# A change to a kernel

A Trainium2 kernel in raw Bass. Each change is traced through the code before it is run; then its result is given, and at the end why.

## The inputs

From the reference program:

~~~python
kernel_name = 'mk_gnn_resnorm_d1_gnn_r32_2a2f4e'
_drawn_inputs = setup_inputs
def setup_inputs(seed: int=0):
    np.random.seed(seed)
    _w = jnp.asarray
    def _rec_inputs():
        import jax
        import jax.numpy as jnp
        _gk = jax.random.key(seed)
        x = -0.000202 + 1 * jax.random.normal(jax.random.fold_in(_gk, 1), (50000, 64), jnp.float32)
        _s = jax.random.randint(jax.random.fold_in(_gk, 2), (25000,), 0, 50000, jnp.int32)
        _d = jax.random.randint(jax.random.fold_in(_gk, 3), (25000,), 0, 50000, jnp.int32)
        _loop = jnp.arange(50000, dtype=jnp.int32)
        src = jnp.concatenate([_s, _d, _loop])
        dst = jnp.concatenate([_d, _s, _loop])
        _o = jnp.argsort(dst, stable=True)
        src = src[_o]
        dst = dst[_o]
        return (x, src, dst)
    x, src, dst = _rec_inputs()
    def _L0_gnn_setup():
        import jax, jax.numpy as jnp
        import numpy as np
        N_NODES = 3125
        N_EDGES = 50000
        D = 64
        def _ngcf_conv(x, W1, W2, src, dst, n_nodes):
            ones = jnp.ones(src.shape[0], dtype=x.dtype)
            deg_out = jnp.clip(jax.ops.segment_sum(ones, src, num_segments=n_nodes), 1.0)
            deg_in = jnp.clip(jax.ops.segment_sum(ones, dst, num_segments=n_nodes), 1.0)
            norm = jax.lax.rsqrt(deg_out[src] * deg_in[dst])
            h_src = x[src]
            h_dst = x[dst]
            msg = (h_src @ W1 + h_src * h_dst @ W2) * norm[:, None]
            agg = jax.ops.segment_sum(msg, dst, num_segments=n_nodes)
            return x @ W1 + agg
        key = jax.random.key(seed)
        ks = jax.random.split(key, 8)
        s = 1.0 / np.sqrt(D)
        return {'x': jax.random.normal(ks[0], (N_NODES, D), dtype=jnp.float32), 'edge_src': jax.random.randint(ks[1], (N_EDGES,), 0, N_NODES, dtype=jnp.int32), 'edge_dst': jax.random.randint(ks[2], (N_EDGES,), 0, N_NODES, dtype=jnp.int32), 'W1_1': jax.random.normal(ks[3], (D, D), dtype=jnp.float32) * s, 'W2_1': jax.random.normal(ks[4], (D, D), dtype=jnp.float32) * s, 'W1_2': jax.random.normal(ks[5], (D, D), dtype=jnp.float32) * s, 'W2_2': jax.random.normal(ks[6], (D, D), dtype=jnp.float32) * s}
    _L0_gnn_all = _L0_gnn_setup()
    _L0_gnn_in = {k: v for k, v in _L0_gnn_all.items() if k in ('W1_1', 'W2_1', 'W1_2', 'W2_2')}
    del _L0_gnn_all
    return {'x': x, 'src': src, 'dst': dst, 'L0_gnn_W1_1': _L0_gnn_in['W1_1'], 'L0_gnn_W2_1': _L0_gnn_in['W2_1'], 'L0_gnn_W1_2': _L0_gnn_in['W1_2'], 'L0_gnn_W2_2': _L0_gnn_in['W2_2']}
def setup_inputs(seed=0):
    import zlib
    import numpy as np
    out = dict(_drawn_inputs(seed))
    spreads = {}
    factors = {}
    for name, (base, spread) in spreads.items():
        noise = np.random.default_rng([zlib.crc32(name.encode()), seed]).standard_normal(out[name].shape)
        drawn = base * np.exp(spread * noise) if base else spread * noise
        out[name] = jnp.asarray(drawn.astype(out[name].dtype))
    for name, factor in factors.items():
        out[name] = (out[name] * factor).astype(out[name].dtype)
    return out
~~~

## The kernel

This version passes the check below. Parts that the changes do not touch are left out, as marked.

~~~python
from contextlib import ExitStack
import numpy as np
import concourse.bass as bass
from concourse import mybir
P = 128
N_NODES, D, N_EDGES = 50000, 64, 100000
EPS = 1e-5
F32 = mybir.dt.float32
I32 = mybir.dt.int32
F16 = mybir.dt.float16
BF16 = mybir.dt.bfloat16
ALU = mybir.AluOpType
ACT = mybir.ActivationFunctionType
AX = mybir.AxisListType
TILES = 392
# ... lines 16 to 22 stand in the diff
LOW = 1024
def band(c):
    return range(max(0, (P * c - REACH) // CAP + 1), min(TILES - 1, (P * c + P - 1) // CAP) + 1)
RUN = 8 * P
EB = RUN // P
EP = -(-N_EDGES // RUN)
RAWS = EP * EB
LAST_RUN = N_EDGES - (EP - 1) * RUN
FULL_RUNS = 96
# ... lines 32 to 42 left out
SPAN = 128
# ... lines 44 to 50 left out
EARLY = 6
EARLY_FRAMES = {0: (0, EARLY)}
assert all(8 * b < FRAME_TILE[f + 1] for f, (_, b) in EARLY_FRAMES.items())
AHEAD = 1
# ... lines 55 to 62 left out
def top(a):
    return a.bitcast(BF16).rearrange("p (d two) -> p d two", two=2)[:, :, 1]
def tops(a):
    return top(a.rearrange("p c d -> p (c d)")).rearrange("p (c d) -> p c d", d=D)
def prepare(nc, x, src, dst, tables, keepers):
    k = keepers
    with ExitStack() as ctx:
        def sb(name, shape, dt=F32):
            return ctx.enter_context(nc.sbuf_tensor("a_" + name, shape, dt))
        def sem(name):
            return k.stack.enter_context(nc.semaphore("a_" + name))
# ... lines 74 to 77 left out
        at = [0, 0, RAWS // 2, 0, 0]
# ... lines 79 to 89 left out
        lane, col, stile, slane, low = (scratch(XH, RUN // 2, F16) for _ in range(5))
# ... lines 91 to 104 left out
        square = row_f[:, 0:TILES]
        lane16 = sb("lane16", [P, 8 * EARLY], F16)
        lane_hot = [hot[1][:, :, 40 + 8 * j:48 + 8 * j] for j in range(2)]
# ... lines 108 to 114 stand in the diff
        made, kept_made, float_made, shifted_made, number_made = (sem(n) for n in ("made", "kept_made", "float_made", "shifted_made", "number_made"))
        base_made, base_up, carry_made, carry_down = sem("base_made"), sem("base_up"), sem("carry_made"), sem("carry_down")
        ints_made, halves_made, turned, copied, rel_made, checked = (sem(n) for n in (
            "ints_made", "halves_made", "turned", "copied", "rel_made", "checked"))
        hots_made, spread_made, piece_placed, slots_taken, nodes_taken, idle_lanes = (sem(n) for n in (
# ... lines 120 to 126 left out
        x_full = x[0:FULL_TILES * P, :].rearrange("(t p) d -> p t d", p=P)
# ... lines 128 to 137 left out
        def sync(sp):
            rows = bass.AP(dst.tensor, 0, [[RUN, FULL_RUNS], [1, RUN + 1]])
# ... lines 140 to 155 left out
            sp.wait_ge(checked, 1)
# ... lines 157 to 163 stand in the diff
                    sp.wait_ge(x_in[q], X_LANDED[q])
                sp.dma_start(table[:, a * ROW:b * ROW], k.xh[:, a:b, :].rearrange("p t d -> p (t d)")).then_inc(table_out, 16)
            sp.wait_ge(w_in, 64)
            sp.wait_ge(zero_out, 32)
# ... lines 168 to 438 left out
            def norms(i):
                a, b = NORM_TILES[i]
                r, q, d = root[:, a:b], square[:, a:b], k.deg[:, a:b]
                dve.wait_ge(root_made, i + 1)
                step(V.reciprocal(r, r))
                step(V.scalar_tensor_tensor(q, r, -0.5, r, ALU.mult, ALU.mult))
                step(V.tensor_tensor(q, q, d, ALU.mult))
                V.scalar_tensor_tensor(k.xh[:, a:b, D], q, 1.5, r, ALU.add, ALU.mult).then_inc(norm_made, 1)
# ... lines 447 to 530 left out
STEPS_A_ROUND = 6
ROUNDS = 7
BATCH = [8] * (STEPS_A_ROUND * (ROUNDS + 1)) + [4, 4, 2]
FIRST = [sum(BATCH[:b]) for b in range(len(BATCH) + 1)]
BATCHES = len(BATCH)
LAST_TILE = [FIRST[b + 1] - REACH // P for b in range(BATCHES - 1)] + [TILES - 1]
GROUP = [(a, b + 1) for a, b in zip([0] + [t + 1 for t in LAST_TILE], LAST_TILE)]
# ... lines 538 to 546 stand in the diff
COUNT_AT[1] = {s: len(COUNT_AT[0]) + n for n, s in enumerate(STEPS_A_ROUND * r + j for r in range(1, ROUNDS + 1) for j in COUNT_STEPS[1])}
COUNT_AT[0][COUNT_FIRST] = len(UNITS) - 1
COUNTS = [[COUNT_AT[l][s] for s in sorted(COUNT_AT[l])] for l in range(2)]
assert all(b - a == 8 for a, b in UNITS[:-1])
END_GROUPS = (GROUPS - 4, GROUPS - 3, GROUPS - 2, GROUPS - 1)
END_TILE = GROUP[END_GROUPS[0]][0]
# ... lines 553 to 558 left out
def batch_of(chunk):
    return max(b for b in range(BATCHES) if FIRST[b] <= chunk)
# ... lines 561 to 570 stand in the diff
        assert list(band(c + later)) == [t + later for t in band(c)]
        assert [g + STEPS_A_ROUND for g in range(GROUPS) if BEGINS[g] == c] == [g for g in range(GROUPS) if BEGINS[g] == c + later]
def layer(nc, l, x, out, tables, flag, keepers):
    k = keepers
    with ExitStack() as ctx:
        def sb(name, shape, dt=F32):
            return ctx.enter_context(nc.sbuf_tensor(f"c{l}_" + name, shape, dt))
        def sem(name):
            return k.stack.enter_context(nc.semaphore(f"c{l}_" + name))
# ... lines 580 to 640 stand in the diff
        b0, b1, b2 = range(BATCHES - 3, BATCHES)
        g0, g1, g2, g3 = END_GROUPS
        assert all(ended(b0 - 1 - i) == [g0 - i] for i in range(5))
        assert ended(b0) == [g1] and ended(b1) == [g2] and ended(b2) == [g3] and len(STEPS) == STEPS_A_ROUND * (ROUNDS + 1)
        def done(eng, s, v):
            if v > 0:
# ... lines 647 to 673 stand in the diff
            def store(g):
                a, b = GROUP[g]
                if l == 1 and g >= g0 - 1:
# ... lines 677 to 690 stand in the diff
                        fetch_end()
# ... lines 692 to 702 stand in the diff
                pool.wait_ge(k.numbers_made, 1)
                pool.wait_ge(k.zero_out, 32)
                pool.wait_ge(k.table_out, 16 * len(NORM_TILES))
            for b in range((BEGUN, 0)[l], BATCHES):
                for i in range(BATCH[b]):
# ... lines 708 to 714 stand in the diff
                pe.wait_ge(k.lanes_hot, b + 1)
# ... lines 716 to 722 left out
            def until(semaphore, first, turn, more):
                pe.wait_ge(semaphore, first if turn is None else turn * more + first)
            def add_up(b, turn=None):
                until(sel_made, b + 1, turn, STEPS_A_ROUND)
# ... lines 727 to 745 stand in the diff
                for i in range(b - a):
                    last = nc.tensor.matmul(k.p_count[:, 0:TILES], hot_l[:, :, i], hot_t[:, i], start=u == COUNTS[0][0] and i == 0,
                                            stop=True, skip_group_check=True)
# ... lines 749 to 758 stand in the diff
                    weights = w_centred[:, :]
                for n in range(wide(g)):
                    last = nc.tensor.matmul(out_bank(g)[:, n, :], uvt[:, g % 2, n, :], weights, start=True, stop=True)
                last.then_inc(multiplied, 1)
# ... lines 763 to 772 left out
            def one_step(s, turn=None):
# ... lines 774 to 788 stand in the diff
            for b in LOOKUPS.values():
# ... lines 790 to 792 left out
            with pe.Fori(0, ROUNDS) as turn:
                for s in range(STEPS_A_ROUND, 2 * STEPS_A_ROUND):
# ... lines 795 to 811 stand in the diff
            def add_own(g):
# ... lines 813 to 816 left out
                last.then_inc(own_made, 1)
# ... lines 818 to 831 stand in the diff
                w = wide(g)
                for h in range(0, w, 4):
                    n = min(4, w - h)
                    last = A(uvt[:, g % 2, h:h + n, :], turn_bank(g, h)[:, 0:n, :], ACT.Copy)
# ... lines 836 to 858 stand in the diff
                done(act, var_made, g)
                A(sq[:, 0:wide(g)], z[:, g % 4, 0:wide(g)], ACT.Square).then_inc(squared, 1)
            def deviate(g):
                act.wait_ge(var_made, g + 1)
# ... lines 863 to 871 stand in the diff
                act.wait_ge(k.zero_out, 32)
            A(lane16[:, :], k.grid[:, 1, BACK:BACK + CHUNKS], ACT.Copy).then_inc(lanes_read, 1)
            if l == 0:
                for b in LOOKUPS.values():
                    act.wait_ge(k.lanes_turned, b + 1)
                    A(lane_hot_t[b - AHEAD], lanes_bank(b), ACT.Copy).then_inc(k.lanes_back, 1)
                act.wait_ge(k.table_out, 16 * len(NORM_TILES))
# ... lines 879 to 929 stand in the diff
                square(g1)
# ... lines 931 to 933 left out
                square(g3)
# ... lines 935 to 941 stand in the diff
# ... lines 942 to 966 left out
            def select(b):
# ... lines 968 to 970 left out
                for i in range(BATCH[b]):
# ... lines 972 to 975 left out
                    if i == BATCH[b] - 1:
# ... lines 977 to 986 stand in the diff
                    if b in LOOKUPS:
                        pick(LOOKUPS[b], i)
# ... lines 989 to 1008 stand in the diff
                done(dve, counted, i)
                dve.wait_ge(lanes_read, 1)
                V.tensor_tensor(hot_l[:, :, 0:n], k.lanes8[:, :, 0:n], lane16[:, c:c + n].unsqueeze(1).to_broadcast([P, P, n]), ALU.is_equal)
                for m in range(n):
                    slot = slice(BACK + c + m, BACK + c + m + 1)
# ... lines 1014 to 1053 stand in the diff
                V.tensor_tensor(uv[:, j, 0:w, 0, :], bank[:, 0:w], h, ALU.add)
                V.tensor_tensor(uv[:, j, 0:w, 1, :], bank[:, 0:w], h, ALU.mult).then_inc(uv_made, 1)
# ... lines 1056 to 1066 left out
            def centre_end(g):
                dve.wait_ge(multiplied, g + 1)
                dve.wait_ge(settled, 3)
                done(dve, y_made, min(g - 3, g0 - 1))
                if g == g3:
# ... lines 1072 to 1082 stand in the diff
                dve.wait_ge(total_made, g + 1)
                V.scalar_tensor_tensor(z[:, j, 0:w], total[:, j, 0:w].unsqueeze(2).to_broadcast([P, w, D]), -1.0 / D, bank,
                                       ALU.mult, ALU.add).then_inc(centred, 1)
# ... lines 1086 to 1120 left out
            if l == 0:
                dve.wait_ge(k.lead_done, 1)
                dve.wait_ge(k.zero_out, 32)
            else:
                V.memset(std[:, :, :], 1.0)
                V.memset(var[:, :, :], 1.0)
# ... lines 1127 to 1141 stand in the diff
                if l == 1:
# ... lines 1143 to 1152 left out
                    norm_of(LOOKUPS[s])
# ... lines 1154 to 1161 stand in the diff
                        centre_weights()
                    if s == VERDICT:
                        verdict()
            def join_up(g):
                join(g)
# ... lines 1167 to 1196 stand in the diff
                vary(g0 - 1)
# ... lines 1198 to 1226 left out
G_DRAM = {"g_table": (N_NODES, D), "g_hidden": (N_NODES, D), "g_sums": (N_NODES + GP, D),
          "g_deg0": (N_NODES + GP, 1), "g_deg1": (N_NODES + GP, 1)}
def general_path(nc, x, src, dst, weights, out, dram, run_if):
    with ExitStack() as ctx:
        def sb(name, shape, dt=F32):
            return ctx.enter_context(nc.sbuf_tensor("g_" + name, shape, dt))
        def sem(name):
            return ctx.enter_context(nc.semaphore("g_" + name))
        ident, before = sb("ident", [GP, GP]), sb("before", [GP, GP])
        spare_i, spare = sb("spare_i", [GP, 1], I32), sb("spare", [GP, 1])
        ones, zero, eps = sb("ones", [GP, 1]), sb("zero", [GP, G_GROUP * D]), sb("eps", [GP, 1])
# ... lines 1238 to 1241 left out
        n_before, first, shifted, to_f = (sb(n, [GP, 1]) for n in ("n_before", "first", "shifted", "to_f"))
        to_i = sb("to_i", [GP, 1], I32)
        rows, total = sb("rows", [GP, D]), sb("total", [GP, D])
        deg, root, norm, newton = (sb(n, [GP, 2, G_TILES]) for n in ("deg", "root", "norm", "newton"))
        xg, sg, yg, zg, sq = (sb(n, [GP, G_GROUP, D]) for n in ("xg", "sg", "yg", "zg", "sq"))
        uv, uvt = sb("uv", [GP, G_GROUP, 2, D]), sb("uvt", [P, G_GROUP, GP])
        mean, var, std, rstd = (sb(n, [GP, G_GROUP]) for n in ("mean", "var", "std", "rstd"))
        res = sb("res", [GP, G_GROUP, D])
        p_row = ctx.enter_context(nc.psum_tensor("g_p_row", [GP, 512], F32))
        p_sum = ctx.enter_context(nc.psum_tensor("g_p_sum", [GP, 512], F32))
        p_turn = [ctx.enter_context(nc.psum_tensor(f"g_p_turn{h}", [P, 512], F32)) for h in range(2)]
        p_out = ctx.enter_context(nc.psum_tensor("g_p_out", [GP, 512], F32))
        made, consts, cleared, w_in = sem("made"), sem("consts"), sem("cleared"), sem("w_in")
        key_in, key_spread, key_turned, same_made = sem("key_in"), sem("key_spread"), sem("key_turned"), sem("same_made")
        gathered, summed, total_made, added = sem("gathered"), sem("summed"), sem("total_made"), sem("added")
        deg_in, deg_made, rooted = sem("deg_in"), sem("deg_made"), sem("rooted")
        group_in, sums_in, uv_made, turned, uvt_made = sem("group_in"), sem("sums_in"), sem("uv_made"), sem("turned"), sem("uvt_made")
        multiplied, act_made, centred, squared = sem("multiplied"), sem("act_made"), sem("centred"), sem("squared")
# ... lines 1260 to 1485 left out
        k.ident, k.ones, k.eps = (keep(n, [P, w], F32, ctx) for n, w in (("ident", P), ("ones", 1), ("eps", 1)))
# ... lines 1487 to 1494 left out
        k.xh = keep("xh", [P, TILES, ROW], F32, ctx)
def in_block(nc, *stages):
    with nc.Block() as block:
# ... lines 1498 to 1510 left out
        def _(act):
# ... lines 1512 to 1514 left out
        def _(dve):
# ... lines 1516 to 1518 left out
def build(nc, x, src, dst, weights, out, dram):
    tables = [dram["table0"], dram["table1"]]
    with ExitStack() as last:
# ... lines 1522 to 1524 left out
        with ExitStack() as ctx:
            k = Kept(keep, ctx, weights)
            k.stack = ctx
            k.w_in, k.zero_out, k.table_out, k.numbers_made, k.lead_done = (
                ctx.enter_context(nc.semaphore("k_" + n)) for n in ("w_in", "zero_out", "table_out", "numbers_made", "lead_done"))
            k.lanes_hot, k.lanes_turned, k.lanes_back, k.degree_met, k.degree_picked, k.found, k.root_found = (
                ctx.enter_context(nc.semaphore("k_" + n)) for n in (
                    "lanes_hot", "lanes_turned", "lanes_back", "degree_met", "degree_picked", "found", "root_found"))
            k.gathered = [ctx.enter_context(nc.semaphore(f"k_gathered{j}")) for j in range(RINGS[0])]
# ... lines 1534 to 1544 left out
def kernel(**inputs):
# ... lines 1546 to 1549 left out
    for name in INPUTS:
        a = np.ascontiguousarray(inputs[name])
        arrays["in_" + name] = a
# ... lines 1553 to 1559 stand in the diff
~~~

## The check

Each version is built for the chip and then run in the instruction-level simulator with its race detector on. The run must end, and the outputs must be finite and agree with the reference within bounds. A version can fail by a data race, a semaphore race, a deadlock, NaN or inf, wrong values, a read of memory that it has not written, or a refusal by the build. The simulator fills memory that was never written with NaN and refuses most reads of bytes that still belong to an earlier tile.

## Change 1, to the kernel above

~~~diff
--- before.py
+++ after.py
@@ -16,7 +16,6 @@
 FULL_TILES = N_NODES // P
 LAST_ROWS = N_NODES - FULL_TILES * P
 ROW = D + 1
-THREE = 3 * D // 2
 CAP = P
 REACH = 4 * P
 CHUNKS = 394
@@ -108,7 +107,7 @@
         lane_hot_t = [hot[2][:, :, 40 + 8 * j:48 + 8 * j] for j in range(2)]
         picks = spread[:, :, :, :, :].rearrange("p j a w r -> p (j a w r)")[:, 0:16 * TILES].rearrange("p (n t) -> p n t", t=TILES)
         root_up, square_up = sb("root_up", [P, 8 * AHEAD]), sb("square_up", [P, 8 * AHEAD])
-        zero, nil = sb("zero", [1, THREE]), sb("nil", [P, 4 * SPAN], F16)
+        zero, nil = sb("zero", [1, ROW]), sb("nil", [P, 4 * SPAN], F16)
         bank = [ctx.enter_context(nc.psum_tensor(f"a_bank{i}", [P, 512], F32)) for i in range(8)]
         padded, num_made, dst_in, src_in = sem("padded"), sem("num_made"), sem("dst_in"), sem("src_in")
         built, consts, w_in, zero_out, table_out = sem("built"), sem("consts"), k.w_in, k.zero_out, k.table_out
@@ -157,7 +156,7 @@
             for i in range(early, len(X_LOADS)):
                 load(i)
             for l in range(2):
-                sp.dma_start(tables[l][0:1, :], zero[0:1, 0:(ROW, THREE)[l]]).then_inc(zero_out, 16)
+                sp.dma_start(tables[l][0:1, :], zero[0:1, 0:(ROW, D)[l]]).then_inc(zero_out, 16)
             for n, (a, b) in enumerate(NORM_TILES):
                 sp.wait_ge(norm_made, n + 1)
                 for q in sorted({X_PART[i] for i, (first, last) in enumerate(X_LOADS) if a < last and first < b}):
@@ -538,9 +537,10 @@
 GROUPS = len(GROUP)
 GN = 8
 RINGS = (8, 3)
-BANKS = 3
+BLOCK = 4
+ST_BANKS = 3
 HALF_BATCH = 4
-COUNT_STEPS = [(0, 3), (0, 1, 2, 3, 4)]
+COUNT_STEPS = [(0, 1, 3, 4), (0, 2, 4)]
 COUNT_FIRST = STEPS_A_ROUND - 1
 UNITS = [(c, min(c + 8, CHUNKS)) for c in range(0, CHUNKS, 8)]
 COUNT_AT = [{s: n for n, s in enumerate(STEPS_A_ROUND * r + j for r in range(1, ROUNDS + 1) for j in COUNT_STEPS[0])}, {}]
@@ -561,10 +561,16 @@
 BEGINS = [CAP * a // P for a, _ in GROUP]
 ENDS = [batch_of(min(CHUNKS - 1, (CAP * (b - 1) + REACH - 1) // P)) for _, b in GROUP]
 GROUP_OF = [g for g, (a, b) in enumerate(GROUP) for _ in range(a, b)]
+def block_of(t):
+    return (t + BLOCK - 1) // BLOCK, (t + BLOCK - 1) % BLOCK
+BLOCKS = block_of(TILES - 1)[0] + 1
+LAST_BLOCK = [block_of(b - 1)[0] for _, b in GROUP]
+GROUP_OF_BLOCK = [min(g for g in range(GROUPS) if LAST_BLOCK[g] >= k) for k in range(BLOCKS)]
 def ended(s):
     return [g for g in range(GROUPS) if ENDS[g] == s]
 assert GROUPS == BATCHES and all(ended(b) == [b] for b in range(BATCHES))
-assert STEPS_A_ROUND % BANKS == STEPS_A_ROUND % RINGS[1] == STEPS_A_ROUND % 2 == 0
+assert 2 * STEPS_A_ROUND % ST_BANKS == STEPS_A_ROUND % RINGS[1] == STEPS_A_ROUND % 2 == 0
+assert all(FIRST[s] + BLOCK - 1 == BLOCK * 2 * s + BLOCK - 1 for s in range(BATCHES - 3)) and sum(-(-n // HALF_BATCH) for n in BATCH) == BLOCKS
 for s in range(STEPS_A_ROUND, STEPS_A_ROUND * ROUNDS):
     later = STEPS_A_ROUND * 8
     for c in range(FIRST[s], FIRST[s + 1]):
@@ -580,61 +586,63 @@
         def ps(name, shape):
             return ctx.enter_context(nc.psum_tensor(f"c{l}_" + name, shape, F32))
         RING = RINGS[l]
-        rows = k.rows if l == 0 else sb("rows", [P, RING, 8, THREE])
+        rows = k.rows if l == 0 else sb("rows", [P, RING, 8, 2 * D])
         sel = sb("sel", [P, 2, 8, 4 * P], BF16)
         hot_l, hot_t, lane16 = sb("hot_l", [P, P, 8], F16), sb("hot_t", [P, 8, TILES], F16), sb("lane16", [P, CHUNKS], F16)
         own = sb("own", [P, 2, GN, D])
         uv, uvt = sb("uv", [P, 2, GN, 2, D]), sb("uvt", [P, 2, GN, P])
-        y = sb("y", [P, 4, GN, (THREE, D)[l]])
-        own_end = sb("own_end", [P, TILES - END_TILE, D])
+        Y_RING = (4, 3)[l]
+        y = sb("y", [P, Y_RING, GN, D])
+        own_tile = (END_TILE, GROUP[END_GROUPS[1]][0])[l]
+        own_end = sb("own_end", [P, TILES - own_tile, D])
+        lo = sb("lo", [P, 2, 8, 2 * D], BF16)
+        st, folder = sb("st", [P, 2, BLOCK * P]), sb("folder", [P, D])
         if l == 0:
-            rest, lo = sb("rest", [P, 2, 8, D]), sb("lo", [P, 2, 8, D], BF16)
-            flat = hot_t[:, :, :].rearrange("p i t -> p (i t)")[:, 0:4 * GN * D].bitcast(F32).rearrange("p (j t d) -> p j t d", j=2, d=D)
+            pairs = sb("pairs", [P, 2, 8, 2, D])
             picks = sb("picks", [P, 2, TILES], F16)
             lane_hot = [sel[:, 1].rearrange("p c w -> p (c w)").bitcast(F16)[:, j * 8 * P:(j + 1) * 8 * P].rearrange("p (l i) -> p l i", i=8)
                         for j in range(4)] + [hot_l]
             lane_hot_t = [a[:, :, :].rearrange("p t d -> p (t d)").bitcast(F16)[:, j * 8 * P:(j + 1) * 8 * P] for a, n in ((own_end, 2), (hot_t, 3)) for j in range(n)]
             root_up, square_up = sb("root_up", [P, 8]), sb("square_up", [P, 8])
-            yr = sb("yr", [P, 2, 8, D])
             checks = sb("checks", [P, 2])
             filled, here = (own_end[:, :, :].rearrange("p t d -> p (t d)")[:, j * 512:j * 512 + n] for j, n in enumerate((CHUNKS, TILES)))
         else:
-            res, z, sq = sb("res", [P, 3, GN, D]), sb("z", [P, 4, GN, D]), sb("sq", [P, GN, D])
+            res, z, sq = sb("res", [P, 2, GN, D]), sb("z", [P, 4, GN, D]), sb("sq", [P, GN, D])
             total, var, std, rstd = (sb(n, [P, 4, GN]) for n in ("total", "var", "std", "rstd"))
             res_end, total_end = sb("res_end", [P, TILES - END_TILE, D]), sb("total_end", [P, TILES - END_TILE])
             w_total, w_centred = sb("w_total", [P, 1]), sb("w_centred", [P, D])
             totals, bad = sb("totals", [1, 4]), sb("bad", [1, 4])
             differs = hot_t[:, 0]
-        p_sum = [ps(f"sum{i}", [P, GN, D]) for i in range(BANKS)]
-        p_out = [ps(f"out{i}", [P, GN, D]) for i in range(2)]
+        p_st = [ps(f"st{i}", [P, BLOCK * P]) for i in range(ST_BANKS)]
+        p_fold, p_out = ps("fold", [P, GN, D]), ps("out", [P, GN, D])
         p_turn = [ps(f"turn{i}", [P, 4, P]) for i in range(2)]
         sel_made, summed, own_made, scaled_made, sums_made, uv_made, turned, uvt_made, multiplied = (sem(n) for n in (
             "sel_made", "summed", "own_made", "scaled_made", "sums_made", "uv_made", "turned", "uvt_made", "multiplied"))
+        st_made, folded, folder_made = sem("st_made"), sem("folded"), sem("folder_made")
         y_made, step_made, own_end_made = sem("y_made"), sem("step_made"), sem("own_end_made")
         hots_made, counted, lanes_read, split = sem("hots_made"), sem("counted"), sem("lanes_read"), sem("split")
+        rest_made = sem("rest_made")
         if l == 0:
-            rows_scaled, rest_made, hidden_made = (sem(n) for n in ("rows_scaled", "rest_made", "hidden_made"))
-            flat_made, high_made = sem("flat_made"), sem("high_made")
+            rows_scaled, hidden_made = sem("rows_scaled"), sem("hidden_made")
         else:
             cleared, z_made, total_made, centred, squared, var_made, std_made, rstd_made = (sem(n) for n in (
                 "cleared", "z_made", "total_made", "centred", "squared", "var_made", "std_made", "rstd_made"))
             tally_made, tallied, tail_out = sem("tally_made"), sem("tallied"), sem("tail_out")
             end_in, end_total, settled, w_made, last_made = (sem(n) for n in ("end_in", "end_total", "settled", "w_made", "last_made"))
         gathered = k.gathered if l == 0 else [sem(f"gathered{j}") for j in range(RING)]
-        stored = [sem(f"stored{j}") for j in range(4)]
+        stored = [sem(f"stored{j}") for j in range(Y_RING)]
         if l == 1:
-            res_in = [sem(f"res_in{j}") for j in range(3)]
+            res_in = [sem(f"res_in{j}") for j in range(2)]
         x_full = x[0:FULL_TILES * P, :].rearrange("(t p) d -> p t d", p=P)
         out_full = out[0:FULL_TILES * P, :].rearrange("(t p) d -> p t d", p=P)
-        def first_and_rest(a):
-            return a.bitcast(BF16)[:, :, 0:D], a[:, :, D // 2:THREE]
-        def halves(a):
-            return a.bitcast(BF16).rearrange("p c (d two) -> p c d two", two=2)
-        def parts(b):
+        def pair(b):
             if l == 0:
-                return tops(yr[:, b % 2]), tops(rest[:, b % 2]), lo[:, b % 2]
-            first, left = first_and_rest(rows[:, b % RING])
-            return first, halves(left)[:, :, :, 1], halves(left)[:, :, :, 0]
+                return pairs[:, b % 2]
+            return rows[:, b % RING].rearrange("p c (q d) -> p c q d", q=2)
+        def high(a, n, q):
+            return a.bitcast(BF16).rearrange("p c q (d two) -> p c q d two", two=2)[:, 0:n, q, :, 1]
+        def weights_of(b, i):
+            return top(pair(b)[:, i].rearrange("p q d -> p (q d)")), lo[:, b % 2, i]
         def sums_of(b):
             return sum(-(-n // HALF_BATCH) for n in BATCH[:b + 1]) if b >= 0 else 0
         STEPS = range(BATCHES - 3)
@@ -647,27 +655,30 @@
                 eng.wait_ge(s, v)
         LOOKUPS = {b - AHEAD: b for b in range(AHEAD, EARLY)} if l == 0 else {}
         def lanes_bank(b):
-            bank = (p_out + p_turn + p_sum[2:])[b - AHEAD]
-            return bank[:, :, :].rearrange("p a c -> p (a c)").bitcast(F16)
+            bank = (p_out, *p_turn, p_fold, p_st[2])[b - AHEAD]
+            return (bank[:, :] if b - AHEAD == 4 else bank[:, :, :].rearrange("p a c -> p (a c)")).bitcast(F16)
         def landed(eng, b):
             eng.wait_ge(gathered[b % RING], 16 * sum(BATCH[b % RING:b + 1:RING]))
         def wide(g):
             return GROUP[g][1] - GROUP[g][0]
         def at_end(a, g):
-            return a[:, GROUP[g][0] - END_TILE:GROUP[g][1] - END_TILE]
+            first = own_tile if a is own_end else END_TILE
+            return a[:, GROUP[g][0] - first:GROUP[g][1] - first]
+        def fold_bank(g):
+            return p_st[g - g2][:, :].rearrange("p (t d) -> p t d", d=D) if g in (g2, g3) else p_fold
         def out_bank(g):
-            return p_sum[(g - 1) % BANKS] if g in (g2, g3) else p_out[g % 2]
+            return fold_bank(g) if g in (g1, g2, g3) else p_out
         def turn_bank(g, n):
             return p_turn[1 if g == g2 else n // 4]
         def sync(sp):
             if l == 1:
                 sp.wait_ge(cleared, 1)
             table1 = tables[1][1:1 + P * TILES, :].rearrange("(p t) d -> p t d", p=P)
-            stores = [0] * 4
+            stores = [0] * Y_RING
             def fetch(g):
                 a, b = GROUP[g]
-                done(sp, z_made, g - 2)
-                sp.dma_start(res[:, g % 3, 0:b - a], x_full[:, a:b, :]).then_inc(res_in[g % 3], 16)
+                done(sp, z_made, g - 1)
+                sp.dma_start(res[:, g % 2, 0:b - a], x_full[:, a:b, :]).then_inc(res_in[g % 2], 16)
             def fetch_end():
                 sp.dma_start(res_end[:, 0:FULL_TILES - END_TILE], x_full[:, END_TILE:FULL_TILES, :]).then_inc(end_in, 16)
                 sp.dma_start(res_end[0:LAST_ROWS, FULL_TILES - END_TILE], x[FULL_TILES * P:N_NODES, :]).then_inc(end_in, 16)
@@ -677,14 +688,12 @@
                     sp.wait_ge(last_made, g - g0 + 2)
                 else:
                     sp.wait_ge(y_made, g + 1)
+                stores[g % Y_RING] += 1
                 if l == 0:
-                    sp.wait_ge(high_made, g + 1)
-                stores[g % 4] += 1
-                if l == 0:
-                    sp.dma_start(table1[:, a:b, :], y[:, g % 4, 0:b - a]).then_inc(stored[g % 4], 16)
+                    sp.dma_start(table1[:, a:b, :], y[:, g % Y_RING, 0:b - a]).then_inc(stored[g % Y_RING], 16)
                     return
                 n = min(b, FULL_TILES) - a
-                sp.dma_start(out_full[:, a:a + n, :], y[:, g % 4, 0:n]).then_inc(stored[g % 4], 16)
+                sp.dma_start(out_full[:, a:a + n, :], y[:, g % Y_RING, 0:n]).then_inc(stored[g % Y_RING], 16)
             for s in STEPS:
                 if l == 1:
                     if s == min(SETTLE_AT) - 8:
@@ -692,11 +701,11 @@
                     for g in ended(s):
                         if g < g0:
                             fetch(g)
-                for g in ended(s - 4 - l):
+                for g in ended(s - 4):
                     store(g)
-            for g in range(g0 - 3 - l, GROUPS):
+            for g in range(g0 - 3, GROUPS):
                 store(g)
-            for j in range(4):
+            for j in range(Y_RING):
                 sp.wait_ge(stored[j], 16 * stores[j])
         def gpsimd(pool):
             if l == 0:
@@ -708,7 +717,7 @@
                     c = FIRST[b] + i
                     if i % HALF_BATCH == 0:
                         done(pool, summed, sums_of(b - RING) - 1 + i // HALF_BATCH)
-                    nc.gpsimd.indirect_dma_start(out=rows[:, b % RING, i], out_offset=None, in_=tables[l],
+                    nc.gpsimd.indirect_dma_start(out=rows[:, b % RING, i, 0:(ROW, D)[l]], out_offset=None, in_=tables[l],
                                                  in_offset=bass.IndirectOffsetOnAxis(ap=k.row_i[:, c:c + 1], axis=0)).then_inc(gathered[b % RING], 16)
         def tensor(pe):
             def turn_lanes(b):
@@ -727,19 +736,33 @@
                 until(split, b + 1, turn, STEPS_A_ROUND)
                 for i in range(BATCH[b]):
                     c = FIRST[b] + i
-                    for g in range(GROUPS):
-                        if BEGINS[g] == c and g >= BANKS:
-                            until(uv_made, g - BANKS + 1, turn, STEPS_A_ROUND)
-                    for n, t in enumerate(band(c)):
-                        g = GROUP_OF[t]
-                        first = c == BEGINS[g] and t == GROUP[g][0]
-                        for q, part in enumerate(parts(b)):
-                            last = nc.tensor.matmul(p_sum[g % BANKS][:, t - GROUP[g][0], :], sel[:, b % 2, i, n * P:(n + 1) * P], part[:, i],
-                                                    start=first and q == 0, stop=q == 2, skip_group_check=True)
+                    tiles = list(band(c))
+                    blocks = sorted({block_of(t)[0] for t in tiles})
+                    opened = block_of(c)[0] if c < TILES and block_of(c)[1] == 0 or c == 0 else None
+                    if opened is not None and opened >= ST_BANKS:
+                        until(st_made, opened - ST_BANKS + 1, turn, 2 * STEPS_A_ROUND)
+                    if opened == 2 and l == 0:
+                        pe.wait_ge(k.lanes_back, EARLY)
+                    for q, part in enumerate(weights_of(b, i)):
+                        for m in blocks:
+                            in_block = [t for t in tiles if block_of(t)[0] == m]
+                            n, at, w = in_block[0] - tiles[0], block_of(in_block[0])[1], len(in_block)
+                            last = nc.tensor.matmul(p_st[m % ST_BANKS][:, at * P:(at + w) * P], part, sel[:, b % 2, i, n * P:(n + w) * P],
+                                                    start=m == opened and q == 0, stop=q == 1, skip_group_check=True)
                     if i == BATCH[b] - 1 or i % HALF_BATCH == HALF_BATCH - 1:
                         last.then_inc(summed, 1)
                     if b in LOOKUPS and i < 3:
                         meet(LOOKUPS[b], 5 + i)
+            def fold(g, turn=None):
+                until(st_made, LAST_BLOCK[g] + 1, turn, 2 * STEPS_A_ROUND)
+                if g == 0:
+                    pe.wait_ge(folder_made, 1)
+                elif g not in (g2, g3):
+                    until(uv_made, g, turn, STEPS_A_ROUND)
+                for n, t in enumerate(range(*GROUP[g])):
+                    m, at = block_of(t)
+                    last = nc.tensor.matmul(fold_bank(g)[:, n, :], st[:, m % 2, at * P:(at + 1) * P], folder[:, :], start=True, stop=True)
+                last.then_inc(folded, 1)
             def count(u, turn=None):
                 a, b = UNITS[u]
                 until(hots_made, COUNTS[l].index(u) + 1, turn, len(COUNT_STEPS[l]))
@@ -749,10 +772,8 @@
                 last.then_inc(counted, 1)
             def multiply(g, turn=None):
                 until(uvt_made, g + 1, turn, STEPS_A_ROUND)
-                if g in (g2, g3):
-                    pe.wait_ge(uv_made, g)
-                elif g >= 2:
-                    until(y_made if l == 0 else centred, g - 1, turn, STEPS_A_ROUND)
+                if g and g not in (g1, g2, g3):
+                    until(y_made if l == 0 else centred, g, turn, STEPS_A_ROUND)
                 weights = k.wcat[:, l, :]
                 if l == 1 and g in END_GROUPS:
                     pe.wait_ge(w_made, 1)
@@ -774,15 +795,17 @@
                 if s in LOOKUPS:
                     for i in range(5):
                         meet(LOOKUPS[s], i)
-                if s == 1 and l == 0:
-                    pe.wait_ge(k.lanes_back, EARLY)
+                for g in ended(s - 1):
+                    fold(g, turn)
                 add_up(s, turn)
+                if s - 1 in COUNT_AT[l] and s - 1 != COUNT_FIRST:
+                    count(COUNT_AT[l][s - 1], turn)
+                for g in ended(s - 2):
+                    multiply(g, turn)
                 for g in ended(s - 1):
                     turn_over(g, turn)
-                for g in ended(s - 2):
-                    multiply(g, turn)
-                if s in COUNT_AT[l]:
-                    count(COUNT_AT[l][s], turn)
+                if s == COUNT_FIRST and l == 0:
+                    count(COUNT_AT[l][s])
             if l == 0:
                 pe.wait_ge(k.lead_done, 1)
                 pe.wait_ge(k.w_in, 64)
@@ -795,17 +818,21 @@
                     one_step(s, turn)
             if l == 1:
                 tally()
+            fold(g0)
             add_up(b0)
             multiply(g0 - 1)
             turn_over(g0)
+            fold(g1)
             add_up(b1)
             add_up(b2)
+            multiply(g0)
             turn_over(g1)
-            multiply(g0)
+            fold(g2)
+            fold(g3)
+            multiply(g1)
             turn_over(g2)
-            multiply(g1)
+            multiply(g2)
             turn_over(g3)
-            multiply(g2)
             multiply(g3)
         def scalar(act):
             A = nc.scalar.activation
@@ -818,14 +845,21 @@
             def add_own_end(g):
                 a, b = GROUP[g]
                 for t in range(a, b):
-                    last = A(own_end[:, t - END_TILE, :], k.xh[:, t, 0:D], ACT.Copy, scale=k.xh[:, t, D:ROW])
+                    last = A(own_end[:, t - own_tile, :], k.xh[:, t, 0:D], ACT.Copy, scale=k.xh[:, t, D:ROW])
                 last.then_inc(own_end_made, 1)
             def scale(g):
                 a, b = GROUP[g]
                 act.wait_ge(sums_made, g + 1)
                 for t in range(a, b):
-                    last = A(p_sum[g % BANKS][:, t - a, :], p_sum[g % BANKS][:, t - a, :], ACT.Copy, scale=k.xh[:, t, D:ROW])
+                    last = A(p_fold[:, t - a, :], p_fold[:, t - a, :], ACT.Copy, scale=k.xh[:, t, D:ROW])
                 last.then_inc(scaled_made, 1)
+            def copy_block(m):
+                act.wait_ge(summed, m + 1)
+                if m >= 2:
+                    act.wait_ge(folded, GROUP_OF_BLOCK[m - 2] + 1)
+                here = [block_of(t)[1] for t in range(TILES) if block_of(t)[0] == m]
+                span = slice(here[0] * P, (here[-1] + 1) * P)
+                A(st[:, m % 2, span], p_st[m % ST_BANKS][:, span], ACT.Copy).then_inc(st_made, 1)
             def turned_back(g):
                 act.wait_ge(turned, g + 1)
                 done(act, multiplied, g - 1)
@@ -836,23 +870,16 @@
                 last.then_inc(uvt_made, 1)
             def relu(g):
                 a, b = GROUP[g]
-                w, bank = b - a, out_bank(g)
-                if g in END_GROUPS:
-                    act.wait_ge(flat_made, g + 1)
-                    from_rows = tops(flat[:, g % 2, 0:w])
-                else:
-                    act.wait_ge(multiplied, g + 1)
-                    A(k.xh[:, a:b, 0:D], bank[:, 0:w, :], ACT.Relu).then_inc(hidden_made, 1)
-                    act.wait_ge(hidden_made, g + 1)
-                    for t in range(a, b):
-                        last = A(bank[:, t - a, :], bank[:, t - a, :], ACT.Relu, scale=k.xh[:, t, D:ROW])
-                    last.then_inc(flat_made, 1)
-                    act.wait_ge(flat_made, g + 1)
-                    from_rows = bank[:, 0:w]
-                done(act, stored[g % 4], 16 * (g // 4))
-                A(first_and_rest(y[:, g % 4, 0:w])[0], from_rows, ACT.Copy).then_inc(high_made, 1)
+                act.wait_ge(multiplied, g + 1)
+                A(k.xh[:, a:b, 0:D], p_out[:, 0:b - a, :], ACT.Relu).then_inc(hidden_made, 1)
+                act.wait_ge(hidden_made, g + 1)
+                done(act, stored[g % Y_RING], 16 * (g // Y_RING))
+                for t in range(a, b):
+                    last = A(y[:, g % Y_RING, t - a, :], p_out[:, t - a, :], ACT.Relu, scale=k.xh[:, t, D:ROW])
+                last.then_inc(y_made, 1)
             def hidden_end(g):
                 a, b = GROUP[g]
+                act.wait_ge(multiplied, g + 1)
                 A(k.xh[:, a:b, 0:D], out_bank(g)[:, 0:b - a, :], ACT.Relu).then_inc(hidden_made, 1)
             def square(g):
                 act.wait_ge(centred, g + 1)
@@ -863,9 +890,9 @@
                 A(std[:, g % 4], var[:, g % 4], ACT.Sqrt, bias=k.eps[:, :], scale=1.0 / D).then_inc(std_made, 1)
             def normalize(g):
                 act.wait_ge(rstd_made, g + 1)
-                done(act, stored[g % 4], 16 * (g // 4))
+                done(act, stored[g % Y_RING], 16 * (g // Y_RING))
                 for n in range(wide(g)):
-                    last = A(y[:, g % 4, n, :], z[:, g % 4, n, :], ACT.Copy, scale=rstd[:, g % 4, n:n + 1])
+                    last = A(y[:, g % Y_RING, n, :], z[:, g % 4, n, :], ACT.Copy, scale=rstd[:, g % 4, n:n + 1])
                 last.then_inc(y_made, 1)
             if l == 0:
                 act.wait_ge(k.lead_done, 1)
@@ -879,51 +906,57 @@
             for s in STEPS:
                 for g in ended(s - 2):
                     turned_back(g)
-                if l == 1:
+                if l == 0:
+                    for g in ended(s - 3):
+                        relu(g)
+                else:
                     for g in ended(s - 4):
                         square(g)
                     for g in ended(s - 5):
                         deviate(g)
+                        normalize(g)
                 for g in ended(s - 1):
                     scale(g)
+                copy_block(2 * s)
                 for g in ended(s):
                     add_own(g)
                 if s in OWN_AT:
                     add_own_end(OWN_AT[s])
-                if l == 0:
-                    for g in ended(s - 3):
-                        relu(g)
-                else:
-                    for g in ended(s - 5):
-                        normalize(g)
                 if s in LOOKUPS:
                     act.wait_ge(k.found, s + 2)
                     A(root_up[:, :], k.degree[:, 8 * LOOKUPS[s]:8 * LOOKUPS[s] + 8], ACT.Sqrt).then_inc(k.root_found, 1)
+                copy_block(2 * s + 1)
             turned_back(g0 - 1)
-            scale(g0)
             if l == 0:
                 relu(g0 - 2)
+                scale(g0)
+                copy_block(BLOCKS - 3)
                 relu(g0 - 1)
                 turned_back(g0)
+                copy_block(BLOCKS - 2)
+                copy_block(BLOCKS - 1)
                 turned_back(g1)
                 turned_back(g2)
                 turned_back(g3)
                 for g in END_GROUPS:
-                    relu(g)
                     hidden_end(g)
             else:
                 square(g0 - 3)
                 deviate(g0 - 4)
                 normalize(g0 - 4)
+                scale(g0)
+                copy_block(BLOCKS - 3)
                 square(g0 - 2)
                 deviate(g0 - 3)
                 normalize(g0 - 3)
+                turned_back(g0)
+                copy_block(BLOCKS - 2)
+                copy_block(BLOCKS - 1)
+                square(g0 - 1)
                 deviate(g0 - 2)
-                turned_back(g0)
-                square(g0 - 1)
+                normalize(g0 - 2)
                 turned_back(g1)
                 deviate(g0 - 1)
-                normalize(g0 - 2)
                 turned_back(g2)
                 turned_back(g3)
                 square(g0)
@@ -935,7 +968,7 @@
                 deviate(g2)
                 deviate(g3)
                 act.wait_ge(last_made, 5)
-                act.dma_start(out[FULL_TILES * P:N_NODES, :], y[0:LAST_ROWS, g3 % 4, wide(g3) - 2]).then_inc(tail_out, 16)
+                act.dma_start(out[FULL_TILES * P:N_NODES, :], y[0:LAST_ROWS, g3 % Y_RING, wide(g3) - 2]).then_inc(tail_out, 16)
                 act.wait_ge(tail_out, 16)
         def vector(dve):
             V = nc.vector
@@ -977,10 +1010,19 @@
                         last.then_inc(sel_made, 1)
                     if b - 1 in LOOKUPS and i % 2 == 1:
                         pick(LOOKUPS[b - 1], 4 + i // 2)
-            def last_part(b):
-                left = first_and_rest(rows[:, b % RING, 0:BATCH[b]])[1]
+            def rest_of(b, n):
+                p = pair(b)
+                V.tensor_tensor(p[:, 0:n, 1, :], p[:, 0:n, 0, :], high(p, n, 0), ALU.subtract).then_inc(rest_made, 1)
+            def low_of(b, n):
+                p = pair(b)
+                dve.wait_ge(rest_made, b + 1)
+                V.tensor_tensor(lo[:, b % 2, 0:n, 0:D], p[:, 0:n, 1, :], high(p, n, 1), ALU.subtract).then_inc(split, 1)
+            def parts_of(b):
+                n = BATCH[b]
                 landed(dve, b)
-                V.tensor_tensor(halves(left)[:, :, :, 0], left, halves(left)[:, :, :, 1], ALU.subtract).then_inc(split, 1)
+                rest_of(b, n)
+                done(dve, summed, sums_of(b - 2))
+                low_of(b, n)
             def cut(b):
                 n, j = BATCH[b], b % 2
                 def pick_next(i):
@@ -989,20 +1031,13 @@
                 pick_next(0)
                 landed(dve, b)
                 done(dve, summed, sums_of(b - 2))
-                V.tensor_tensor(yr[:, j, 0:n], rows[:, b % RING, 0:n, 0:D], rows[:, b % RING, 0:n, D:ROW].to_broadcast([P, n, D]), ALU.mult).then_inc(rows_scaled, 1)
+                V.tensor_tensor(pairs[:, j, 0:n, 0, :], rows[:, b % RING, 0:n, 0:D], rows[:, b % RING, 0:n, D:ROW].to_broadcast([P, n, D]), ALU.mult).then_inc(rows_scaled, 1)
                 pick_next(1)
                 dve.wait_ge(rows_scaled, b + 1)
-                high = yr[:, j, 0:n].rearrange("p c d -> p (c d)")
-                V.tensor_tensor(rest[:, j, 0:n].rearrange("p c d -> p (c d)"), high, top(high), ALU.subtract).then_inc(rest_made, 1)
+                rest_of(b, n)
                 pick_next(2)
-                dve.wait_ge(rest_made, b + 1)
-                low = rest[:, j, 0:n].rearrange("p c d -> p (c d)")
-                V.tensor_tensor(lo[:, j, 0:n].rearrange("p c d -> p (c d)"), low, top(low), ALU.subtract).then_inc(split, 1)
+                low_of(b, n)
                 pick_next(3)
-            def rests(g):
-                dve.wait_ge(high_made, g + 1)
-                first, left = first_and_rest(y[:, g % 4, 0:wide(g)])
-                V.tensor_tensor(left, p_out[g % 2][:, 0:wide(g)], first, ALU.subtract).then_inc(y_made, 1)
             def hots(u):
                 i = COUNTS[l].index(u)
                 c, n = UNITS[u][0], UNITS[u][1] - UNITS[u][0]
@@ -1014,40 +1049,35 @@
                     last = V.tensor_scalar(hot_t[:, m], k.place[:, 0:TILES], k.grid[:, 0, slot], None, ALU.is_equal)
                 last.then_inc(hots_made, 1)
             def join(g):
-                w, bank = wide(g), p_sum[g % BANKS]
+                w, bank = wide(g), fold_bank(g)
                 if g > g0:
                     dve.wait_ge(own_end_made, g - g0)
                     own_rows = at_end(own_end, g)
                 else:
                     dve.wait_ge(own_made, g + 1)
                     own_rows = own[:, g % 2, 0:w]
-                dve.wait_ge(summed, sums_of(ENDS[g]))
+                dve.wait_ge(folded, g + 1)
                 V.tensor_tensor(bank[:, 0:w], bank[:, 0:w], own_rows, ALU.add).then_inc(sums_made, 1)
             def norms(g):
                 a, b = GROUP[g]
                 return k.xh[:, a:b, D:ROW].to_broadcast([P, b - a, D])
             def scale(g):
-                bank = p_sum[g % BANKS][:, 0:wide(g)]
+                bank = fold_bank(g)[:, 0:wide(g)]
                 dve.wait_ge(sums_made, g + 1)
                 V.tensor_tensor(bank, bank, norms(g), ALU.mult).then_inc(scaled_made, 1)
             def end_rows(g):
-                w, j = wide(g), g % 2
+                w = wide(g)
                 dve.wait_ge(multiplied, g + 1)
-                dve.wait_ge(flat_made, g)
-                dve.wait_ge(counted, len(COUNTS[0]))
-                done(dve, high_made, g - 1)
-                V.scalar_tensor_tensor(flat[:, j, 0:w], out_bank(g)[:, 0:w], 0.0, norms(g), ALU.max, ALU.mult).then_inc(flat_made, 1)
-                dve.wait_ge(flat_made, g + 1)
-                done(dve, stored[g % 4], 16 * (g // 4))
-                V.tensor_tensor(first_and_rest(y[:, g % 4, 0:w])[1], flat[:, j, 0:w], tops(flat[:, j, 0:w]), ALU.subtract).then_inc(y_made, 1)
+                done(dve, stored[g % Y_RING], 16 * (g // Y_RING))
+                V.scalar_tensor_tensor(y[:, g % Y_RING, 0:w], out_bank(g)[:, 0:w], 0.0, norms(g), ALU.max, ALU.mult).then_inc(y_made, 1)
             def normalize(g):
                 w, j = wide(g), g % 4
                 dve.wait_ge(rstd_made, g + 1)
-                done(dve, stored[g % 4], 16 * (g // 4))
-                V.tensor_tensor(y[:, g % 4, 0:w], z[:, j, 0:w], rstd[:, j, 0:w].unsqueeze(2).to_broadcast([P, w, D]), ALU.mult).then_inc(last_made, 1)
+                done(dve, stored[g % Y_RING], 16 * (g // Y_RING))
+                V.tensor_tensor(y[:, g % Y_RING, 0:w], z[:, j, 0:w], rstd[:, j, 0:w].unsqueeze(2).to_broadcast([P, w, D]), ALU.mult).then_inc(last_made, 1)
             def products(g):
                 a, b = GROUP[g]
-                w, j, bank = b - a, g % 2, p_sum[g % BANKS]
+                w, j, bank = b - a, g % 2, fold_bank(g)
                 h = k.xh[:, a:b, 0:D]
                 dve.wait_ge(scaled_made, g + 1)
                 done(dve, turned, g - 1)
@@ -1072,11 +1102,11 @@
                     dve.wait_ge(last_made, 1)
                 V.tensor_tensor(z[:, g % 4, 0:wide(g)], at_end(res_end, g), out_bank(g)[:, 0:wide(g)], ALU.add).then_inc(centred, 1)
             def centre(g):
-                w, j, r = wide(g), g % 4, g % 3
+                w, j, r = wide(g), g % 4, g % 2
                 dve.wait_ge(multiplied, g + 1)
-                dve.wait_ge(res_in[r], 16 * (g // 3 + 1))
+                dve.wait_ge(res_in[r], 16 * (g // 2 + 1))
                 done(dve, y_made, g - 3)
-                bank = p_out[g % 2][:, 0:w]
+                bank = p_out[:, 0:w]
                 V.tensor_tensor(bank, res[:, r, 0:w], bank, ALU.add).then_inc(z_made, 1)
                 dve.wait_ge(z_made, g + 1)
                 V.tensor_reduce(total[:, j, 0:w], bank, AX.X, ALU.add).then_inc(total_made, 1)
@@ -1127,15 +1157,17 @@
                 V.memset(res_end[:, FULL_TILES - END_TILE:, :], 0.0).then_inc(cleared, 1)
             for b in LOOKUPS.values():
                 lane_hots(b)
+            V.memset(lo[:, :, :, D:2 * D], 0.0)
+            V.tensor_tensor(folder[:, :], k.ident[:, 0:D], k.ident[:, D:P], ALU.add).then_inc(folder_made, 1)
             select(0)
-            split_up = (cut, last_part)[l]
+            split_up = (cut, parts_of)[l]
             for s in STEPS:
                 split_up(s)
+                if l == 1:
+                    for g in ended(s - 3):
+                        centre(g)
                 for g in ended(s - 1):
                     join(g)
-                if l == 0:
-                    for g in ended(s - 4):
-                        rests(g)
                 select(s + 1)
                 if s in LOOKUPS:
                     degree_of(LOOKUPS[s])
@@ -1154,8 +1186,6 @@
                 if l == 1:
                     for g in ended(s - 4):
                         vary(g)
-                    for g in ended(s - 3):
-                        centre(g)
                     if s in SETTLE_AT:
                         settle(SETTLE_AT[s])
                     if s == max(SETTLE_AT) + 4:
@@ -1167,30 +1197,25 @@
                 scale(g)
                 products(g)
             split_up(b0)
+            if l == 1:
+                centre(g0 - 2)
             join(g0)
-            if l == 0:
-                rests(g0 - 3)
             select(b1)
             if l == 1:
                 deviate(g0 - 4)
             products(g0)
             if l == 1:
                 vary(g0 - 3)
-                centre(g0 - 2)
             split_up(b1)
-            if l == 0:
-                rests(g0 - 2)
-            else:
+            if l == 1:
                 deviate(g0 - 3)
+                centre(g0 - 1)
                 vary(g0 - 2)
                 verdict_end()
             join_up(g1)
             select(b2)
             split_up(b2)
-            if l == 0:
-                rests(g0 - 1)
-            else:
-                centre(g0 - 1)
+            if l == 1:
                 deviate(g0 - 2)
             join_up(g2)
             if l == 1:
@@ -1553,7 +1578,7 @@
         aps[name] = nc.dram_tensor("in_" + name, a.shape, mybir.dt.from_np(a.dtype), kind="ExternalInput").ap()
     out = nc.dram_tensor("out", (N_NODES, D), F32, kind="ExternalOutput").ap()
     dram = {n: nc.dram_tensor(n, s, F32, kind="Internal").ap()
-            for n, s in dict(G_DRAM, table0=(1 + P * TILES, ROW), table1=(1 + P * TILES, THREE)).items()}
+            for n, s in dict(G_DRAM, table0=(1 + P * TILES, ROW), table1=(1 + P * TILES, D)).items()}
     build(nc, aps["x"], aps["src"], aps["dst"], [aps[n] for n in INPUTS[3:]], out, dram)
     r = run_bass_kernel_spmd(nc, [arrays], core_ids=[0])
     return r.results[0]["out"]
~~~

### Trace

1. Hunks in order.
- `THREE` removed; `zero` becomes `[1, ROW]`; row 0 of `table1` is zeroed with `D` columns.
- `BLOCK = 4`, `ST_BANKS = 3`, new `COUNT_STEPS`; `block_of`, `BLOCKS`, `LAST_BLOCK`, `GROUP_OF_BLOCK`, two asserts.
- Buffers: `rows` `2*D` wide, `Y_RING` (4, 3), `own_end` from `own_tile`, new `lo`, `st`, `folder`, `pairs`; `res` ring 2; PSUM `p_st[0..2]`, `p_fold`, one `p_out`; semaphores `st_made`, `folded`, `folder_made`.
- `pair`, `high`, `weights_of`; `lanes_bank`, `fold_bank`, `out_bank` remapped.
- SP: `fetch` ring 2, stores at `s - 4`, `high_made` wait gone.
- Gather writes columns `0:(ROW, D)[l]`.
- PE: `add_up` with operands swapped, new `fold`, `multiply` waits, new step order and tail.
- ACT: `copy_block`, `scale` on `p_fold`, new `relu`, a wait in `hidden_end`, new order.
- DVE: `rest_of`, `low_of`, `parts_of`, `join`, `end_rows`, `centre` moved, memset of `lo`, `folder`.
- `table1` shape `D`.

2. Constants. BATCHES = 51, FIRST[48] = 384. GROUP[0] = tiles 0..4, GROUP[g] = 8g-3..8g+4, g0 = 47, g1 = 48 (381..384), g2 = 49 (385..388), g3 = 50 (389..391). `band(c)` is c-3..c. `block_of(391)` = (98, 2), so BLOCKS = 99; the half-batch sum is 96+1+1+1 = 99, and the assert holds. Block m is tiles 4m-3..4m; LAST_BLOCK[g] = 2g+1 to g = 47, then 96, 97, 98. Counts: 28 + 21 + 1 = 50 units, matching `UNITS`. PSUM holds 3+1+1+2 banks plus `k.p_count`, 8 in all.

3. Space, layer 1, per partition. Growth: `rows` +3072, `lo` +4096, `st` +4096, `folder` +256 = 11520. Shrink: `y` -2048, `res` -2048, `own_end` (19 to 11 tiles) -2048. Net +5376 bytes. Layer 0: `y` -4096, `rest`, `yr` -8192, `pairs` +8192, `lo` +2048, `st` and `folder` +4352, net +2304. The keeper allocations are left out, so no total can be formed.

4. Accumulation in `p_st`. Block m opens at c = 4m-3 (block 0 at c = 0) and gets its last matmul at c = 4m+3. `summed` reaches m+1 after chunk 4m+3, exactly what `copy_block(m)` waits for; block 98 ends at chunk 393, `summed` = 99. The `start` matmul writes only column slot 0. The Trainium skill, "PSUM — Partial Sum Buffer", states that such a matmul clears the bits of the whole bank, so later slots overwrite on first touch and then add. At most two blocks are open and they sit in different banks. Bank reuse waits `st_made >= opened - 2`. Block 0 is copied on slot 3 only, block 98 on slots 0..2, all written.

5. Bank period inside `Fori`. The body is traced for s = 6..11 and repeats every 12 blocks; 12 % 3 = 0 and 12 % 2 = 0. `until(st_made, ..., 2 * STEPS_A_ROUND)` matches two copies a step.

6. Operands. The stationary `top(pair)` is [128, 128] bf16: high part then middle part, so outputs 0..63 and 64..127. `lo` adds the low part to rows 0..63; its upper half is zeroed by `V.memset(lo[:, :, :, D:2 * D], 0.0)`. That memset has no increment, but PE reads `lo` only after `split`, raised by a later instruction of the same FIFO engine. `folder[p, d]` is 1 for p = d and p = d+64, so `fold` sums both halves in fp32. The sum is exact in the three parts.

7. Layer 1 rows. The gather writes columns 0:64, `rest_of` writes 64:128. Before `rest_of(b)` DVE waits `landed(b)`; those gathers waited `summed >= sums_of(b-3) - 1 + i//4`, so the second half covers all of batch b-3. For b2 = 50 (2 chunks, slot 2) the wait is 96-1 = 95, covering chunks 0..3 of batch 47. Closed.

8. `st` and `p_fold`. `copy_block(m)` waits `folded >= GROUP_OF_BLOCK[m-2] + 1`; block 2s-2 belongs to group s-1, folded at the start of PE step s. `fold(g)` waits `uv_made >= g`, after `products(g-1)`, the last reader of `p_fold`. The line calling `products` in the loop is left out; `turn_over(s-1)` needs it within step s, before `fold(s)`.

9. Deadlock in the loop? PE step s: `fold(s-1)` needs `st_made >= 2s`, from ACT step s-1. Opening block 2s+2 at chunk 8s+5 needs the same count. ACT step s: `scale(s-1)` needs `join(s-1)`, needing `fold(s-1)` and, in layer 1, `centre(s-3)`, needing `multiply(s-3)` of PE step s-1 and `fetch(s-3)`. `fetch(g)` waits `z_made >= g-1`, i.e. `centre(g-2)`. SP `store(s-4)` in layer 1 waits `normalize(s-4)` at ACT step s+1, then `fetch(s+1)` is needed only at DVE step s+4. `normalize(g)` waits the store of g-3, already issued. ACT `deviate(s-5)` waits `vary(s-5)` from DVE step s-1; ACT `normalize(s-5)` waits the DVE `deviate(s-5)`, whose call line is left out. In the tail that call follows `select(b1)`, which follows `join(g0)`, which needs `fold(g0)` and copies 94, 95 from step 47, so the same order in the loop leaves no cycle: `select(s+1)` needs `add_up(s-1)` only.

10. Single `p_out`. `multiply(g)` waits `y_made`/`centred >= g`, after the last read of group g-1. Layer 0: `relu(g)` at ACT step g+3 precedes `multiply(g+1)` in PE step g+3. Tail: `multiply(g0)` waits `y_made >= 47` from `relu(46)`. For g1..g3 the output goes to the fold bank, ordered through `uvt_made`, `turned`, `uv_made`.

11. Tail banks. `fold(g2)` writes `p_st[0]`, last used by block 96, after `st_made >= 98`; `fold(g3)` writes `p_st[1]`, block 97, after `st_made >= 99`. Both copies are complete.

12. Tail of layer 0: `relu(g)` is dropped for the end groups. In the old code it waited `flat_made >= g+1`, so `hidden_end(g)` read the bank after the `end_rows` instruction that read it. Now ACT runs `act.wait_ge(multiplied, g + 1)` and reads `out_bank(g)`; DVE `end_rows(g)` runs `dve.wait_ge(multiplied, g + 1)` and reads the same `out_bank(g)`, all 128 partitions. `end_rows` also lost its `flat_made`, `counted` and `high_made` waits. Neither waits on `hidden_made` or `y_made`. For g3: ACT has finished `hidden_end(g2)` and DVE `end_rows(g2)`, both stand on `multiplied >= 51`, and both read `p_st[1]` on release. The same PSUM page states that two engines on one bank and quadrant collide, a ScalarE read against a VectorE read included. The call site of `end_rows` is left out; the function itself carries no ordering.

13. Other end accesses. `hidden_end` writes `xh[..., 0:D]` while `end_rows` reads column `D`, different bytes. `y_made` passes from ACT to DVE at g0: `end_rows(47)` follows `multiply(47)`, which waited 47, so the counts stay ordered. The `lanes_back` wait now stands before block 2 opens `p_st[2]`, ahead of `fold(0)`.

14. Weighing. Values, counts and the loop close. The one open finding is step 12: unordered ACT and DVE reads of one PSUM bank for each of the four end groups of layer 0, which the removed `relu(g)` had ordered. Space growth is possible as an earlier refusal but unshown. The forecast is a PSUM bank conflict reported as a data race, first at g0 on `p_out`.

Verdict before the run: it fails with a data race (chance of passing: 30 in 100).

### Result

The version failed with a data race.

~~~text
PsumBankConflict: PSUM bank conflict (core 0): Activation READ(c0_out) and the earlier DVE READ(c0_out) both use PSUM bank 5, partitions 0-31, and nothing orders them: the earlier instruction is DVE instruction #1225 and engine Activation is only synchronized with DVE instructions through #1224.
Prior Instruction I-7655 : DVE TensorScalarPtr wait:S[c0_stored3]>=176 out=[dt.float32@c0_y_set+1536:[[2048, 128], [1, 512]]] in=[dt.float32@c0_out_set:[[512, 128], [1, 512]], 0, dt.float32@k_xh_set+24309:[[25480, 128], [65, 8], [0, 64]]] op0=AluOpType.max reverse0=False op1=AluOpType.mult reverse1=False apply_transpose=False is_tensor_scalar_addr=False is_scalar_tensor_tensor=True is_tensor_tensor_scan=False negate_second_output=False  update:S[c0_y_made]++1
Current Instruction I-5663 : ACT Activation wait:S[c0_multiplied]>=48 out=[dt.float32@k_xh_set+24245:[[25480, 128], [65, 8], [1, 64]]] in=[dt.float32@c0_out_set:[[512, 128], [1, 512]], 0, 1, 0] func=ActivationFunctionType.Relu  update:S[c0_hidden_made]++1
~~~

## Trying a fix

Step 12 found this fault. ACT I-5663 is `hidden_end(g0)`, released by `c0_multiplied` at 48; DVE I-7655 is `end_rows(g0)`, reading the same `c0_out`, bank 5. The repair makes `hidden_end` wait for `y_made`, which `end_rows` raises, for all four end groups.

~~~diff
--- before.py
+++ after.py
@@ -880,5 +880,5 @@
             def hidden_end(g):
                 a, b = GROUP[g]
-                act.wait_ge(multiplied, g + 1)
+                act.wait_ge(y_made, g + 1)
                 A(k.xh[:, a:b, 0:D], out_bank(g)[:, 0:b - a, :], ACT.Relu).then_inc(hidden_made, 1)
             def square(g):
~~~

In layer 0 `relu` raises `y_made` to 47 and `end_rows` to 48..51, so `hidden_end(g)` starts only after the matching DVE read, which itself waited for `multiplied`. `multiply(g0)` waits for 47 first, keeping ACT and DVE increments ordered. No `end_rows` wait needs `hidden_end`, so no cycle appears. The remaining risk is layer 1, perhaps not yet run: its two-slot `res`, three-slot `y` and the new tail order, whose counts close where printed. Chance of passing: 79 in 100.

The patched version passed the check.

The run confirms that the one changed wait lets the whole check end clean, layer 1 included; the patched version was not run on a chip. The patch cures the fault: ACT's read of each end bank now follows the DVE read of it. It gives up only the collision-prone overlap of those two reads, and no part of the change. The calls of `end_rows` are left out, so the try's claim that no cycle appears rested on their place; the run settles it for the check.

## Why change 1 failed

The rule comes from the Trainium skill, "PSUM — Partial Sum Buffer": two engines on one bank and quadrant collide, a ScalarE read against a VectorE read included. Before the change, `relu(g)` ran just before `hidden_end(g)` and waited on `flat_made`, which the bank-reading instruction of `end_rows` raised.

On a chip, overlapping reads raise `PSUM_COLLISION` with status 1004 and mostly return wrong data, so the change is unsafe on the chip too (not run).

The trace in hindsight. Step 12 decided it, and step 14 placed it correctly at g0 on `p_out`. Step 12 had to leave open the left-out call site of `end_rows`; the message confirms its finding.

One false phrase, in step 4: "writes only column slot 0". Block 0 opens at c = 0 with tile 0, and `block_of(0)` = (0, 3), so its `start` matmul writes slot 3.

Step 3 formed no total, and steps 8 and 9 rested on left-out calls of `products` and the DVE `deviate`. The patched version differs in one wait, so space, deadlock and values are settled for the check.

To carry over. When a call is removed from an engine's sequence, list the waits it carried for the instructions after it. Where two engines use the same PSUM bank and quadrant, even if both only read, check that a wait, or a chain of waits through other engines, puts one access after the other has completed; a shared wait on the matmul orders neither against the other.
